# A change to a kernel

A Trainium2 kernel in raw Bass. Each change is traced through the code before it is run; then its result is given, and at the end why.

## The inputs

From the reference program:

~~~python
kernel_name = 'mk_macaron_d1_jaxref_r8_aeec90'
_drawn_inputs = setup_inputs
def setup_inputs(seed: int=0):
    np.random.seed(seed)
    _w = jnp.asarray
    def _L0_attn_setup():
        import jax, jax.numpy as jnp
        import numpy as np
        B, L, D, P = (4, 512, 128, 32)
        EPS = 1e-08
        def _feature_map(x):
            return jax.nn.elu(x) + 1.0
        key = jax.random.key(seed)
        kx, kq, kk, kv, kp = jax.random.split(key, 5)
        x = jax.random.normal(kx, (B, L, D), dtype=jnp.float32)
        scale = 1.0 / np.sqrt(D)
        Wq = jax.random.uniform(kq, (D, D), jnp.float32, -scale, scale)
        Wk = jax.random.uniform(kk, (D, D), jnp.float32, -scale, scale)
        Wv = jax.random.uniform(kv, (D, D), jnp.float32, -scale, scale)
        g = jax.random.normal(kp, (D, P), dtype=jnp.float32)
        proj, _ = jnp.linalg.qr(g, mode='reduced')
        return {'x': x, 'Wq': Wq, 'Wk': Wk, 'Wv': Wv, 'proj': proj}
    _L0_attn_in = _L0_attn_setup()
    def _L0_ffn_setup():
        import jax, jax.numpy as jnp
        import numpy as np
        D_MODEL = 128
        D_FF = 512
        N_EXPERTS = 4
        key = jax.random.key(seed)
        ks = jax.random.split(key, 8)
        s_in = 1.0 / np.sqrt(D_MODEL)
        s_ff = 1.0 / np.sqrt(D_FF)
        x = jax.random.normal(ks[0], (4, 256, D_MODEL), dtype=jnp.float32)
        W1 = jax.random.uniform(ks[1], (N_EXPERTS, D_MODEL, D_FF), jnp.float32, -s_in, s_in)
        b1 = jax.random.uniform(ks[2], (N_EXPERTS, D_FF), jnp.float32, -s_in, s_in)
        W2 = jax.random.uniform(ks[3], (N_EXPERTS, D_FF, D_MODEL), jnp.float32, -s_ff, s_ff)
        b2 = jax.random.uniform(ks[4], (N_EXPERTS, D_MODEL), jnp.float32, -s_ff, s_ff)
        Wg = jax.random.uniform(ks[5], (D_MODEL, N_EXPERTS), jnp.float32, -s_in, s_in)
        bg = jax.random.uniform(ks[6], (N_EXPERTS,), jnp.float32, -s_in, s_in)
        return {'x': x, 'W1': W1, 'b1': b1, 'W2': W2, 'b2': b2, 'Wg': Wg, 'bg': bg}
    _L0_ffn_in = _L0_ffn_setup()
    _d = {'L0_attn_x': _L0_attn_in['x'], 'L0_attn_Wq': _L0_attn_in['Wq'], 'L0_attn_Wk': _L0_attn_in['Wk'], 'L0_attn_Wv': _L0_attn_in['Wv'], 'L0_attn_proj': _L0_attn_in['proj'], 'L0_ffn_W1': _L0_ffn_in['W1'], 'L0_ffn_b1': _L0_ffn_in['b1'], 'L0_ffn_W2': _L0_ffn_in['W2'], 'L0_ffn_b2': _L0_ffn_in['b2'], 'L0_ffn_Wg': _L0_ffn_in['Wg'], 'L0_ffn_bg': _L0_ffn_in['bg']}
    _x0 = _d['L0_attn_x']
    _d['L0_attn_x'] = jax.random.normal(jax.random.fold_in(jax.random.key(seed), 1), (2, 2048, 128), dtype=_x0.dtype)
    del _x0
    return _d
def setup_inputs(seed=0):
    import zlib
    import numpy as np
    out = dict(_drawn_inputs(seed))
    spreads = {}
    factors = {}
    for name, (base, spread) in spreads.items():
        noise = np.random.default_rng([zlib.crc32(name.encode()), seed]).standard_normal(out[name].shape)
        drawn = base * np.exp(spread * noise) if base else spread * noise
        out[name] = jnp.asarray(drawn.astype(out[name].dtype))
    for name, factor in factors.items():
        out[name] = (out[name] * factor).astype(out[name].dtype)
    return out
~~~

## The kernel

This version passes the check below. Parts that the changes do not touch are left out, as marked.

~~~python
import concourse.bass as bass
from concourse import mybir
from contextlib import ExitStack
class Step:
    def __init__(self, j, k, turns16, bufs):
        self.j, self.k, self.turns16, self.bufs = j, k, turns16, bufs
    def plus(self, d):
        k = self.k + d
        return Step(self.j + d, k % self.bufs, self.turns16 + 16 * (k // self.bufs), self.bufs)
    def at_most(self, last):
        return not isinstance(self.j, int) or self.j <= last
def step_of(j, bufs):
    return Step(j, j % bufs, 16 * (j // bufs), bufs)
def run_steps(eng, head, loop_end, n, bufs, body, enter=None, before_loop=None):
    assert head % bufs == 0 and (loop_end - head) % bufs == 0
    shared = None
    for j in range(head):
        if enter and j % bufs == 0:
            shared = enter(j)
        body(step_of(j, bufs), shared)
    if before_loop:
        before_loop()
# ... lines 23 to 26 left out
    for j in range(loop_end, n):
        if enter and j % bufs == 0:
            shared = enter(j)
        body(step_of(j, bufs), shared)
def run_groups(eng, n, parts, before=None):
    most = max(lag for lag, _ in parts)
    loops = (n - 3) // 2
    def peeled(s):
        if before:
            before(s)
        for lag, body in parts:
            if 0 <= s - lag < n:
                body(step_of(s - lag, 2))
    for s in range(3):
        peeled(s)
    if before:
        before(3)
    with eng.Fori(3, 2 + 2 * loops, 2) as i:
        for u in range(2):
            st = Step(i + u, (1 + u) % 2, (i - 1) * 8 + 16 * ((1 + u) // 2), 2)
            for lag, body in parts:
                body(st.plus(-lag))
    for s in range(3 + 2 * loops, n + most):
        for lag, body in parts:
            if 0 <= s - lag < n:
                body(step_of(s - lag, 2))
class Stage:
    AHEAD = 2
    def __init__(self, sem):
        self.sem = sem
    def done(self, instruction):
        instruction.then_inc(self.sem, 1)
def need(eng, stage, j):
    if isinstance(j, int) and j < 0:
        return
    eng.wait_ge(stage.sem, j + 1 + Stage.AHEAD)
def build(nc, x, wq, wk, wv, proj, w1, b1, w2, b2, wg, bg, out):
    f32, bf16, i32 = mybir.dt.float32, mybir.dt.bfloat16, mybir.dt.int32
    ALU, ACT, AX = mybir.AluOpType, mybir.ActivationFunctionType, mybir.AxisListType
    P = 128
    B, L, D = x.shape
    TOKENS = B * L
    NE, _, F = w1.shape
    R = proj.shape[1]
    NC = F // P
    T0 = TOKENS // P
    T1 = T0 + NE - 1
    GS0, GS1 = 4, 5
    NG0, NG1 = T0 // GS0, T1 // GS1
    U = 4
    EW = F + NC
    EPS_LN, EPS_Z = 1e-5, 1e-8
    FAR = 2 * TOKENS
    BANK = 512
    assert D == P and T1 % GS1 == 0 and T0 % GS0 == 0 and B == 2 and B * R <= P
    x_rows = x.rearrange("b l d -> (b l) d").rearrange("(p t) d -> p t d", t=T0)
    out_rows = out.rearrange("b l d -> (b l) d")
    RW0, RW1 = 2 * D, 2 * D + 1
    rows0 = nc.dram_tensor("rows0", (TOKENS, RW0), f32, kind="Internal").ap()
    rows1 = nc.dram_tensor("rows1", (P * T1 + 1, RW1), f32, kind="Internal").ap()
    rows0_v = rows0.rearrange("(p t) c -> p t c", t=T0)
    rows1_v = rows1[0:P * T1, :].rearrange("(p t) c -> p t c", t=T1)
    with ExitStack() as ctx:
        def sb(name, shape, dt=f32):
            return ctx.enter_context(nc.sbuf_tensor(name, shape, dt))
        def pair(name, shape, dt=f32, n=2):
            return [sb(f"{name}{i}", shape, dt) for i in range(n)]
        def sem(name):
            return ctx.enter_context(nc.semaphore(name))
        def stages(prefix, names):
            return {n: Stage(sem(f"s_{prefix}_{n}")) for n in names.split()}
        W1 = sb("W1", [P, NE * EW])
        W2 = sb("W2", [P, NE * EW])
        B2 = sb("B2", [P, NE * EW])
        B1r = sb("B1r", [NE * NC, P])
        Wg = sb("Wg", [P, NE])
        Bg = sb("Bg", [P, NE])
        Wq = sb("Wq", [P, D])
        Wk = sb("Wk", [P, D])
        Wv = sb("Wv", [P, D])
        Pr = sb("Pr", [P, R])
        Wkq = sb("Wkq", [P, 2 * R])
# ... lines 109 to 117 left out
        lane_f = sb("lane_f", [P, T1])
# ... lines 119 to 124 left out
        X0 = sb("X0", [P, T0, D])
        X1 = sb("X1", [P, T1, D + 1])
        STATS = sb("STATS", [P, T1, 6])
        MR = sb("MR", [P, T1, 2])
        VE = sb("VE", [P, T1])
        QT = sb("QT", [B * R, T1 * P])
        DEN = sb("DEN", [P, T1])
        DENE = sb("DENE", [P, T1])
        Z = sb("Z", [P, T1])
        batch = sb("batch", [P, T1, B])
        xn = pair("xn", [P, GS1, D])
        XN = sb("XN", [P, T1, D])
        xnT = pair("xnT", [P, GS1 * P])
# ... lines 138 to 150 left out
        G = sb("G", [B * R, D])
        GT = sb("GT", [P, B * R])
        KV = sb("KV", [B * R, D])
# ... lines 154 to 156 left out
        AV = sb("AV", [P, T1, 3, T1], bf16)
        SL = sb("SL", [P, T1, P], bf16)
# ... lines 159 to 161 left out
        eq, pref, hot, hot2, where, where2, where3 = (
            sb(n, [P, NE, T1]) for n in ("eq", "pref", "hot", "hot2", "where", "where2", "where3"))
        top, first, filled, pos, posx, tile_f, gsum, ra, rb, rc, rd, empty = (
            sb(n, [P, T1]) for n in ("top", "first", "filled", "pos", "posx", "tile_f", "gsum", "ra", "rb", "rc", "rd",
                                     "empty"))
# ... lines 167 to 171 left out
        src = pair("src", [P, T1 + U], i32)
        g_in = pair("g_in", [P, RW1], n=U)
        g_idx = pair("g_idx", [P, 1], i32, n=U)
# ... lines 175 to 181 left out
        PA, PB, PC, PD = (ctx.enter_context(nc.psum_tensor(n, [P, 2 * BANK], f32)) for n in ("PA", "PB", "PC", "PD"))
        def bank(area, i, n):
            return area[:, BANK * i:BANK * i + n]
        PA_BANKS = [bank(PA, i, BANK) for i in range(2)]
        s_w = {n: sem("s_w_" + n) for n in ("w1", "w2", "b1", "b2", "wg", "bg", "wq", "wk", "wv", "pr")}
        HALF = T0 // 2
        s_xload = [sem(f"s_xload{i}") for i in range(2)]
        s_rows0x = sem("s_rows0x")
# ... lines 190 to 192 left out
        s_XN = [sem(f"s_XN{i}") for i in range(2)]
        s_padrow = sem("s_padrow")
        s_const = sem("s_const")
# ... lines 196 to 202 left out
        s_mid = sem("s_mid")
        s_midd = sem("s_midd")
        s_alone = {e.engine: sem(f"s_alone{n}")
                   for n, e in enumerate((nc.gpsimd, nc.vector, nc.tensor, nc.scalar, nc.sync))}
        s_rd = [sem(f"s_route_dve{f}") for f in range(2)]
        s_rp = [sem(f"s_route_pe{f}") for f in range(2)]
        l0 = stages("l0", "mr xn xT xTs mm lg")
        la = stages("la", "mr xn xT xTs mm kx feat km qm den gt qt qts")
        lb = stages("lb", "num x2 stat mean ve rstd nm nmr xn xT xTs mm lg")
        ffn = [stages(f"f{i}", "xT xTs w1e up hT res down out") for i in range(2)]
        s_idx = [sem(f"s_idx{i}") for i in range(2)]
        s_st = sem("s_st")
        s_gather = [[sem(f"s_gather{f}_{i}") for i in range(U)] for f in range(2)]
        s_scatter = [sem(f"s_scatter_{i}") for i in range(U)]
        block = ctx.enter_context(nc.Block())
        def alone(eng):
            eng.sem_inc(s_alone[eng.engine])
        def row(a, t, n=D):
            return a[:, bass.ds(t, 1), 0:n].rearrange("p a d -> p (a d)")
        def ln_variance(eng, f, piece, lo, hi):
            n = LN_STEPS * piece
            def did(i, wait=True):
                nonlocal n
                i.then_inc(s_ln[f], 1)
                n += 1
                if wait:
                    eng.wait_ge(s_ln[f], n)
# ... lines 230 to 237 left out
        LN_STEPS = 7
        def ln_rstd(eng, f, piece, gs, g0, g1):
            eng.wait_ge(s_ln[f], LN_STEPS * (piece + 1))
            for g in range(g0, g1):
                eng.tensor_tensor(MR[:, g * gs:(g + 1) * gs, 1], VE[:, g * gs:(g + 1) * gs], neghalf[:, 0:gs], ALU.pow)\
                   .then_inc(s_pow[f], 1)
        def ln_mr(eng, f, s, gs, st):
            eng.wait_ge(s_pow[f], st.j + 1)
            need(eng, s["xn"], st.j - 2)
            s["mr"].done(eng.tensor_copy(mr[st.k][:, 0:gs, :], MR[:, bass.ds(st.j * gs, gs), :]))
        def xn_free(eng, s, s_copied, st):
            need(eng, s["xT"], st.j - 2)
            if not (isinstance(st.j, int) and st.j < 2):
                eng.wait_ge(s_copied[st.k], st.turns16)
        def ln_norm(eng, X, s, s_copied, gs, st):
            k = st.k
            xn_free(eng, s, s_copied, st)
            need(eng, s["mr"], st.j)
            alone(eng)
            for t in range(gs):
                i = eng.tensor_scalar(xn[k][:, t, :], row(X, st.j * gs + t), mr[k][:, t, 0:1], mr[k][:, t, 1:2],
                                      ALU.subtract, ALU.mult)
            s["xn"].done(i)
        def ln_turn(eng, s, gs, areas, st):
            area = areas[st.k % len(areas)]
            need(eng, s["xn"], st.j)
            need(eng, s["xTs"], st.j - len(areas))
            alone(eng)
            for t in range(gs):
                i = eng.transpose(area[:, t * P:(t + 1) * P], xn[st.k][:, t, :], ident[:, :])
            s["xT"].done(i)
        def ln_copy(eng, s, gs, areas, st):
            area = areas[st.k % len(areas)]
            need(eng, s["xT"], st.j)
            need(eng, s["mm"], st.j - 2)
            s["xTs"].done(eng.activation(xnT[st.k][:, 0:gs * P], area[:, 0:gs * P], ACT.Copy))
        def gate_mm(eng, s, gs, st):
            need(eng, s["xTs"], st.j)
            need(eng, s["lg"], st.j - 2)
            for t in range(gs):
                i = eng.matmul(PB[:, BANK * st.k + t * NE:BANK * st.k + (t + 1) * NE], xnT[st.k][:, t * P:(t + 1) * P],
                               Wg[:, :], start=True, stop=True)
            s["mm"].done(i)
        def gate_add(eng, s, gs, st):
            need(eng, s["mm"], st.j)
            s["lg"].done(eng.tensor_tensor(lg[:, :, bass.ds(st.j * gs, gs)],
                                           bank(PB, st.k, gs * NE).rearrange("p (t e) -> p e t", e=NE),
                                           Bg[:, :].unsqueeze(2).to_broadcast([P, NE, gs]), ALU.add))
        SPLIT = 7
        AT = [{}, {}]
        def te(a, T):
            return a[:, :, 0:T].rearrange("p e t -> p t e")
        def route_dve(eng, f):
            T, n, at = (T0, T1)[f], [0], AT[f]
            def did(i, chain=True):
                i.then_inc(s_rd[f], 1)
                n[0] += 1
                if chain:
                    eng.wait_ge(s_rd[f], n[0])
            def reached(name):
                assert at[name] == n[0], (name, n[0])
            def over_e(a):
                return a[:, 0:T].unsqueeze(1).to_broadcast([P, NE, T])
            def wide(a):
                return a.unsqueeze(2).to_broadcast([P, T, T1])
            need(eng, (l0, lb)[f]["lg"], (NG0, NG1)[f] - 1)
            did(eng.tensor_reduce(top[:, 0:T], te(lg, T), AX.X, ALU.max))
            did(eng.tensor_tensor(eq[:, :, 0:T], lg[:, :, 0:T], over_e(top), ALU.is_ge))
            did(eng.scalar_tensor_tensor(out=pref[:, :, 0:T], in0=eq[:, :, 0:T], scalar=-8.0, in1=exp_no[:, :, 0:T],
                                         op0=ALU.mult, op1=ALU.add))
            did(eng.tensor_reduce(first[:, 0:T], te(pref, T), AX.X, ALU.min))
            did(eng.tensor_tensor(hot[:, :, 0:T], pref[:, :, 0:T], over_e(first), ALU.is_equal))
            h = hot
            if f:
# ... lines 312 to 338 left out
            did(eng.tensor_copy(pos_i[:, 0:T], p_[:, 0:T]))
            did(eng.tensor_scalar(tile_i[:, 0:T], pos_i[:, 0:T], 7, None, ALU.arith_shift_right), False)
            did(eng.tensor_scalar(slot_i[:, 0:T], pos_i[:, 0:T], P - 1, None, ALU.bitwise_and))
            did(eng.tensor_copy(tile_f[:, 0:T], tile_i[:, 0:T]), False)
            did(eng.tensor_copy(slot_b[:, 0:T], slot_i[:, 0:T]))
            a1 = AV[:, 0:T, 0, :]
            did(eng.tensor_tensor(a1, wide(tile_f[:, 0:T]), lane_f[:, :].unsqueeze(1).to_broadcast([P, T, T1]),
                                  ALU.is_equal))
            did(eng.tensor_scalar(AV[:, 0:T, 1, :], a1, part1[:, 0:1], None, ALU.mult), False)
            did(eng.tensor_tensor(AV[:, 0:T, 2, :], a1, wide(lane_f[:, 0:T]), ALU.mult), False)
            for c in range(0, T, SPLIT):
                w = min(SPLIT, T - c)
                did(eng.tensor_tensor(SL[:, c:c + w, :], slot_b[:, c:c + w].unsqueeze(2).to_broadcast([P, w, P]),
                                      lane_b[:, :].unsqueeze(1).to_broadcast([P, w, P]), ALU.is_equal), False)
                reached(f"slots{c // SPLIT}")
            for e in range(1, NE):
                did(eng.tensor_scalar(ge[:, e - 1, :], lane_f[:, :], tstart[:, e:e + 1], float(EW), ALU.is_ge, ALU.mult),
                    e == NE - 1)
            did(eng.tensor_tensor(gsum[:, :], ge[:, 0, :], ge[:, 1, :], ALU.add))
            did(eng.tensor_tensor(expert[f][:, 0:T1], gsum[:, :], ge[:, 2, :], ALU.add), False)
            eng.wait_ge(s_rp[f], 2)
            did(eng.tensor_copy(tab[:, :, :], PC[:, 0:2 * T1].rearrange("p (c t) -> p c t", t=T1)))
            did(eng.tensor_scalar(ra[:, :], tab[:, 0, :], -1.0, float(T), ALU.add, ALU.mult), False)
            did(eng.tensor_scalar(empty[:, :] if f == 0 else rd[:, :], tab[:, 0, :], 0.0, None, ALU.is_equal))
            if f == 0:
                did(eng.tensor_tensor(rb[:, :], ra[:, :], tab[:, 1, :], ALU.add))
                did(eng.tensor_scalar(src[0][:, 0:T1], rb[:, :], 0.0, None, ALU.max), False)
                reached("done")
                did(eng.scalar_tensor_tensor(out=rc[:, :], in0=empty[:, :], scalar=float(FAR), in1=rb[:, :],
                                             op0=ALU.mult, op1=ALU.add), False)
                did(eng.tensor_scalar(filled[:, :], empty[:, :], -1.0, 1.0, ALU.mult, ALU.add), False)
                did(eng.tensor_scalar(batch[:, :, 1], tab[:, 0, :], float(P // B + 1), None, ALU.is_ge))
                did(eng.tensor_copy(X1[:, :, D:D + 1].bitcast(i32).rearrange("p t a -> p (t a)"), rc[:, :]), False)
                did(eng.tensor_tensor(batch[:, :, 0], filled[:, :], batch[:, :, 1], ALU.subtract))
            else:
                did(eng.tensor_tensor(rb[:, :], ra[:, :], tab[:, 1, :], ALU.add), False)
                did(eng.tensor_scalar(rc[:, :], rd[:, :], float((P + 1) * T1), None, ALU.mult))
                did(eng.tensor_tensor(src[1][:, 0:T1], rb[:, :], rc[:, :], ALU.add))
                reached("done")
        def route_counts():
            for f, T in enumerate((T0, T1)):
                c = AT[f]
                c["hot"] = 6 + f
                slots = c["hot"] + 1 + 13 + f + 5 + 3
                for i in range(-(-T // SPLIT)):
                    c[f"slots{i}"] = slots + i + 1
                c["done"] = slots + -(-T // SPLIT) + (NE - 1) + 2 + 3 + (2 if f == 0 else 3)
        route_counts()
        def route_pe(eng, f):
            T = (T0, T1)[f]
            eng.wait_ge(s_rd[f], AT[f]["hot"])
            eng.matmul(PC[:, 0:NE * T], ones_b[:, :], hot_b[:, 0:NE * T], start=True, stop=True)
            eng.matmul(PC[:, BANK:BANK + NE * T], below_b[:, :], hot_b[:, 0:NE * T], start=True, stop=True)\
               .then_inc(s_rp[f], 1)
            for t in range(T):
                if t % SPLIT == 0:
                    eng.wait_ge(s_rd[f], AT[f][f"slots{t // SPLIT}"])
                i = eng.matmul(PC[:, 0:2 * T1], SL[:, t, :], AV[:, t, 1:3, :].rearrange("p c t -> p (c t)"),
                               start=(t == 0), stop=(t == T - 1))
            i.then_inc(s_rp[f], 1)
        def ffn_pool(eng, f):
            s, rows, RW = ffn[f], (rows0, rows1)[f], (RW0, RW1)[f]
            eng.wait_ge(s_rd[f], AT[f]["done"])
            if f == 0:
                eng.wait_ge(s_rows0x, 16)
                for k in range(2):
                    eng.wait_ge(s_rows0n[k], 16 * (NG0 // 2))
            else:
                eng.wait_ge(s_padrow, 16)
                eng.wait_ge(s_rows1x, 16 * NG1)
                for k in range(2):
                    eng.wait_ge(s_rows1n[k], 16 * ((NG1 + 1 - k) // 2))
            def gather(st):
                k = st.k
                need(eng, s["res"], st.j - U)
                alone(eng)
                eng.indirect_dma_start(out=g_in[k][:, 0:RW], out_offset=None, in_=rows,
                                       in_offset=bass.IndirectOffsetOnAxis(ap=g_idx[k][:, 0:1], axis=0))\
                   .then_inc(s_gather[f][k], 16)
            def scatter(st):
                k = st.k
                need(eng, s["out"], st.j)
                alone(eng)
                eng.indirect_dma_start(out=out_rows, out_offset=bass.IndirectOffsetOnAxis(ap=o_idx[k][:, 0:1], axis=0),
                                       in_=o_out[k][:, :], in_offset=None,
                                       bounds_check=TOKENS - 1, oob_is_err=False).then_inc(s_scatter[k], 16)
            eng.wait_ge(s_idx[f], U)
            if f == 0:
                run_steps(eng, U, T1 - T1 % U, T1, U, lambda st, _: gather(st))
                return
            LEAD = U + 2
            for j in range(LEAD):
                gather(step_of(j, U))
            def both(st, _):
                if st.at_most(T1 - 1 - LEAD):
                    gather(st.plus(LEAD))
                scatter(st)
            last = T1 - T1 % U - U
            run_steps(eng, U, last, T1, U, both)
            for k in range(U):
                eng.wait_ge(s_scatter[k], 16 * ((T1 - k + U - 1) // U))
        def experts_of(eng, f, j, n):
            _, values = nc.values_load_multi_w_load_instructions(
                expert[f][0:1, bass.ds(j, n)], engines=[eng.engine], min_val=0, max_val=(NE - 1) * EW,
                skip_runtime_bounds_check_because="DVE sums at most NE-1 comparisons times EW")
            return values
        def ffn_pe(eng, f):
            s = ffn[f]
            ln_at = (RW0, RW1)[f] - D
            if f == 0:
                eng.wait_ge(s_w["w1"], 16)
                eng.wait_ge(s_w["w2"], 16 * NE)
            eng.wait_ge(s_rd[f], AT[f]["done"])
            def turn_in(st):
                eng.wait_ge(s_gather[f][st.k], st.turns16 + 16)
                s["xT"].done(eng.transpose(bank(PD, st.k % 2, P), g_in[st.k][:, ln_at:ln_at + D], ident[:, :]))
# ... lines 455 to 469 left out
            def load(j):
                return experts_of(eng, f, j, min(U, T1 - j) if isinstance(j, int) else U)
# ... lines 472 to 483 left out
        def ffn_act(eng, f):
            s = ffn[f]
            def copy_in(st):
                need(eng, s["xT"], st.j)
                s["xTs"].done(eng.activation(hT_in[st.k % 2][:, :], bank(PD, st.k % 2, P), ACT.Copy))
            def gelu(st):
                need(eng, s["up"], st.j)
                for c in range(NC):
                    i = eng.activation(hT[st.k][:, c * P:(c + 1) * P],
                                       PA[:, BANK * (st.k % 2) + c * P:BANK * (st.k % 2) + (c + 1) * P], ACT.Gelu,
                                       bias=w1e[st.k][:, F + c:F + c + 1])
                s["hT"].done(i)
            copy_in(step_of(0, U))
            copy_in(step_of(1, U))
            gelu(step_of(0, U))
            copy_in(step_of(2, U))
            gelu(step_of(1, U))
            def body(st, _):
                if st.at_most(T1 - 4):
                    copy_in(st.plus(3))
                if st.at_most(T1 - 3):
                    gelu(st.plus(2))
            run_steps(eng, U, T1 - 3, T1, U, body)
        def ffn_dve(eng, f):
            s = ffn[f]
            def weights(st, e):
                s["w1e"].done(eng.tensor_copy(w1e[st.k][:, :], W1[:, bass.ds(e, EW)]))
# ... lines 511 to 528 left out
            def stat(j):
                need(eng, s["out"], j)
                alone(eng)
                eng.bn_stats(row(STATS, j, 6), row(X1, j)).then_inc(s_st, 1)
            def load(j):
                n = U + 1 if not isinstance(j, int) else min(U + 1, T1 - 3 - j)
                return experts_of(eng, f, j + 3, n) if n > 0 else None
            for j in range(U):
                eng.tensor_copy(g_idx[j][:, :], src[f][:, j:j + 1]).then_inc(s_idx[f], 1)
            e0 = experts_of(eng, f, 0, U)
            for j in range(U):
                weights(step_of(j, U), e0[j])
            for j in range(3):
                need(eng, s["xT"], j)
                residual(step_of(j, U), e0[j])
# ... lines 544 to 554 left out
        def masked(eng, o, c, st):
            m = batch[:, bass.ds(st.j * GS1, GS1), :].unsqueeze(3).to_broadcast([P, GS1, B, R])
            return eng.tensor_tensor(o[st.k][:, :, :].rearrange("p t (b r) -> p t b r", b=B),
                                     feat[st.k][:, :, c:c + R].unsqueeze(2).to_broadcast([P, GS1, B, R]), m, ALU.mult)
        def la_features(eng, st):
            k = st.k
            need(eng, la["kx"], st.j)
            need(eng, la["qm"], st.j - 2)
            la["feat"].done(eng.scalar_tensor_tensor(out=feat[k][:, :, :], in0=expo[k][:, :, :], scalar=1.0,
                                                     in1=relu[k][:, :, :], op0=ALU.min, op1=ALU.add))
            need(eng, la["gt"], st.j - 2)
            need(eng, la["feat"], st.j)
            alone(eng)
            la["km"].done(masked(eng, kmask, 0, st))
            la["den"].done(eng.tensor_reduce(DEN[:, bass.ds(st.j * GS1, GS1)], feat[k][:, :, R:2 * R], AX.X, ALU.add))
        def la_query_mask(eng, st):
            need(eng, la["feat"], st.j)
            need(eng, la["qt"], st.j - 2)
            alone(eng)
            la["qm"].done(masked(eng, qmask, R, st))
        def keep_xn(st):
            need(nc.sync, la["xn"], st.j)
            alone(nc.sync)
            nc.sync.dma_start(XN[:, bass.ds(st.j * GS1, GS1), :], xn[st.k][:, :, :]).then_inc(s_XN[st.k], 16)
        def la_sum(eng, st):
            k = st.k
            need(eng, la["km"], st.j)
            eng.wait_ge(s_XN[k], st.turns16 + 16)
            alone(eng)
            for t in range(GS1):
# ... lines 585 to 593 left out
        def la_mm(eng, st):
# ... lines 595 to 599 left out
            la["mm"].done(i)
        def la_act_q(eng, st):
            need(eng, la["qt"], st.j)
            alone(eng)
            la["qts"].done(eng.activation(QT[:, bass.ds(st.j * (GS1 * P), GS1 * P)], PD[0:B * R, 0:GS1 * P], ACT.Copy))
        def la_act_exp(eng, st):
            k = st.k
            need(eng, la["mm"], st.j)
            need(eng, la["feat"], st.j - 2)
            v = bank(PB, k, GS1 * 2 * R)
            eng.activation(relu[k][:, :, :].rearrange("p t c -> p (t c)"), v, ACT.Relu)
            la["kx"].done(eng.activation(expo[k][:, :, :].rearrange("p t c -> p (t c)"), v, ACT.Exp))
        def lb_queries(eng, st):
            need(eng, lb["num"], st.j - 2)
            alone(eng)
            eng.dma_start(qs[st.k][:, :], QT[:, bass.ds(st.j * (GS1 * P), GS1 * P)]).then_inc(s_qs[st.k], 16)
        def lb_rstd(eng, st):
            k = st.k
            need(eng, lb["mean"], st.j)
            need(eng, lb["xn"], st.j - 2)
            alone(eng)
            lb["ve"].done(eng.tensor_scalar(ve[k][:, :], mv[k][:, :, 1], EPS_LN, None, ALU.add))
            lb["nm"].done(eng.tensor_scalar(nmean[k][:, :], mv[k][:, :, 0], -1.0, None, ALU.mult))
            need(eng, lb["ve"], st.j)
            lb["rstd"].done(eng.tensor_tensor(rstd[k][:, :], ve[k][:, :], neghalf[:, 0:GS1], ALU.pow))
            need(eng, lb["nm"], st.j)
            need(eng, lb["rstd"], st.j)
            lb["nmr"].done(eng.tensor_tensor(nmr[k][:, :], nmean[k][:, :], rstd[k][:, :], ALU.mult))
        def lb_num(eng, st):
            eng.wait_ge(s_qs[st.k], st.turns16 + 16)
            need(eng, lb["x2"], st.j - 2)
            alone(eng)
            for t in range(GS1):
                i = eng.matmul((PC, PD)[st.k][:, t * P:(t + 1) * P], qs[st.k][:, t * P:(t + 1) * P], KV[:, :],
                               start=True, stop=True)
            lb["num"].done(i)
# ... lines 636 to 654 left out
        def lb_norm(eng, st):
            k = st.k
            need(eng, lb["nmr"], st.j)
            xn_free(eng, lb, s_rows1n, st)
            alone(eng)
            for t in range(GS1):
                i = eng.activation(xn[k][:, t, :], row(X1, st.j * GS1 + t), ACT.Identity,
                                   bias=nmr[k][:, t:t + 1], scale=rstd[k][:, t:t + 1])
            lb["xn"].done(i)
        def ahead(eng, s, names):
            for n in names.split():
                for _ in range(Stage.AHEAD):
                    eng.sem_inc(s[n].sem)
        @block.sync
        def _(eng):
            for i in range(2):
                eng.dma_start(X0[:, i * HALF:(i + 1) * HALF, :], x_rows[:, i * HALF:(i + 1) * HALF, :])\
                   .then_inc(s_xload[i], 16)
            eng.dma_start(Wg[:, :], wg).then_inc(s_w["wg"], 16)
            eng.dma_start(Bg[:, :], bg.unsqueeze(0).to_broadcast([P, NE])).then_inc(s_w["bg"], 16)
            for n, t, a in (("wq", Wq, wq), ("wk", Wk, wk), ("wv", Wv, wv), ("pr", Pr, proj)):
                eng.dma_start(t[:, :], a).then_inc(s_w[n], 16)
            eng.dma_start(B1r[:, :], b1.rearrange("e (c p) -> (e c) p", p=P)).then_inc(s_w["b1"], 16)
            for i in range(2):
                eng.wait_ge(s_xload[i], 16)
            eng.dma_start(rows0_v[:, :, 0:D], X0[:, :, :]).then_inc(s_rows0x, 16)
            def store0(st):
                need(eng, l0["xn"], st.j)
                alone(eng)
                eng.dma_start(rows0_v[:, bass.ds(st.j * GS0, GS0), D:2 * D], xn[st.k][:, 0:GS0, :])\
                   .then_inc(s_rows0n[st.k], 16)
            run_groups(eng, NG0, [(0, store0)])
            eng.wait_ge(s_const, 9)
            eng.dma_start(rows1[P * T1:P * T1 + 1, :], padrow[:, :]).then_inc(s_padrow, 16)
            def store1x(st):
                need(eng, lb["x2"], st.j)
                alone(eng)
                eng.dma_start(rows1_v[:, bass.ds(st.j * GS1, GS1), 0:D + 1], X1[:, bass.ds(st.j * GS1, GS1), :])\
                   .then_inc(s_rows1x, 16)
            def store1n(st):
                need(eng, lb["xn"], st.j)
                alone(eng)
                eng.dma_start(rows1_v[:, bass.ds(st.j * GS1, GS1), D + 1:RW1],
                              xn[st.k][:, :, :]).then_inc(s_rows1n[st.k], 16)
            run_groups(eng, NG1, [(0, keep_xn)])
            need(eng, la["qts"], NG1 - 1)
            run_groups(eng, NG1, [(0, lambda st: lb_queries(eng, st)), (2, store1x), (3, store1n)])
        @block.gpsimd
        def _(eng):
            ahead(eng, la, "qm")
            ahead(eng, lb, "ve rstd nm nmr")
            eng.memset(ident[:, :], 0.0).then_inc(s_const, 1)
            eng.memset(below[:, :], -1.0).then_inc(s_const, 1)
            eng.memset(neghalf[:, :], -0.5).then_inc(s_const, 1)
            eng.memset(padrow[:, :], 0.0).then_inc(s_const, 1)
            eng.wait_ge(s_const, 4)
            eng.affine_select(out=ident[:, :], in_=ident[:, :], compare_op=ALU.not_equal, fill=1.0, base=0,
                              pattern=[[-1, P]], channel_multiplier=1).then_inc(s_const, 1)
            eng.affine_select(out=below[:, :], in_=below[:, :], compare_op=ALU.is_ge, fill=0.0, base=0,
                              pattern=[[-1, P]], channel_multiplier=1).then_inc(s_const, 1)
            eng.iota(lane_i[:, :], pattern=[[1, P]], base=0, channel_multiplier=0).then_inc(s_const, 1)
            eng.iota(part_i[:, :], pattern=[[1, 1]], base=1, channel_multiplier=1).then_inc(s_const, 1)
            eng.iota(padrow[:, D:D + 1].bitcast(i32), pattern=[[0, 1]], base=FAR, channel_multiplier=0)\
               .then_inc(s_const, 1)
            eng.iota(exp_no_i[:, :, :], pattern=[[1, NE], [0, T1]], base=0, channel_multiplier=0).then_inc(s_const, 1)
            for i in range(2):
                ln_rstd(eng, 0, i, GS0, i * NG0 // 2, (i + 1) * NG0 // 2)
            ffn_pool(eng, 0)
            ln_rstd(eng, 1, 0, GS1, 0, NG1)
            run_groups(eng, NG1, [(0, lambda st: la_query_mask(eng, st))])
            run_groups(eng, NG1, [(0, lambda st: lb_rstd(eng, st))])
            ffn_pool(eng, 1)
        @block.vector
        def _(eng):
            ahead(eng, l0, "mr xn lg")
            ahead(eng, la, "mr xn feat km den")
            ahead(eng, lb, "x2 stat mean lg")
            for f in range(2):
                ahead(eng, ffn[f], "w1e res out")
            eng.wait_ge(s_const, 10)
            eng.memset(ones_b[:, :], 1.0).then_inc(s_constd, 1)
            eng.memset(zeros[:, :], 0.0).then_inc(s_constd, 1)
            for f in range(2):
                eng.memset(src[f][:, T1:T1 + U], 0).then_inc(s_constd, 1)
                eng.memset(expert[f][:, T1:T1 + U], 0).then_inc(s_constd, 1)
            eng.tensor_copy(below_b[:, :], below[:, :]).then_inc(s_constd, 1)
            eng.tensor_copy(lane_b[:, :], lane_i[:, :]).then_inc(s_constd, 1)
            eng.tensor_copy(lane_f[:, :], lane_i[:, 0:T1]).then_inc(s_constd, 1)
            eng.tensor_copy(part1[:, :], part_i[:, :]).then_inc(s_constd, 1)
            eng.tensor_copy(exp_no[:, :, :], exp_no_i[:, :, :]).then_inc(s_constd, 1)
            for i in range(2):
                eng.wait_ge(s_xload[i], 16)
                for t in range(i * HALF, (i + 1) * HALF):
                    eng.bn_stats(STATS[:, t, :], X0[:, t, :]).then_inc(s_st, 1)
                eng.wait_ge(s_st, (i + 1) * HALF)
                ln_variance(eng, 0, i, i * HALF, (i + 1) * HALF)
            eng.wait_ge(s_w["bg"], 16)
            run_groups(eng, NG0, [(0, lambda st: ln_mr(eng, 0, l0, GS0, st)),
                                  (1, lambda st: ln_norm(eng, X0, l0, s_rows0n, GS0, st)),
                                  (3, lambda st: gate_add(eng, l0, GS0, st))])
            route_dve(eng, 0)
            eng.wait_ge(s_w["w1"], 16)
            eng.wait_ge(s_w["b2"], 16)
            b2v = B2[:, :].rearrange("p (e f) -> p e f", e=NE)[:, :, 0:D]
            eng.tensor_scalar(b2v, b2v, 0.5, None, ALU.mult).then_inc(s_foldd, 1)
            eng.wait_ge(s_fold, 1)
            eng.tensor_copy(Wkq[:, :], PD[:, 0:2 * R]).then_inc(s_foldd, 1)
            eng.tensor_copy(WvT[:, :], PD[:, BANK:BANK + D]).then_inc(s_foldd, 1)
            eng.tensor_copy(W1[:, :].rearrange("p (e f) -> p e f", e=NE)[:, :, F:EW],
                            PD[:, 2 * R:2 * R + NE * NC].rearrange("p (e c) -> p e c", e=NE)).then_inc(s_foldd, 1)
            eng.wait_ge(s_foldd, 4)
            ffn_dve(eng, 0)
            eng.wait_ge(s_st, T0 + T1)
            ln_variance(eng, 1, 0, 0, T1)
            run_groups(eng, NG1, [(0, lambda st: ln_mr(eng, 1, la, GS1, st)), (3, lambda st: la_features(eng, st)),
                                  (1, lambda st: ln_norm(eng, X1, la, s_XN, GS1, st))])
            need(eng, la["gt"], NG1 - 1)
            eng.tensor_copy(G[:, :], PC[0:B * R, 0:D]).then_inc(s_midd, 1)
            need(eng, la["den"], NG1 - 1)
            eng.tensor_scalar(DENE[:, :], DEN[:, :], EPS_Z, None, ALU.add).then_inc(s_midd, 1)
            eng.wait_ge(s_midd, 2)
            eng.reciprocal(Z[:, :], DENE[:, :]).then_inc(s_midd, 1)
            eng.wait_ge(s_mid, 1)
            eng.tensor_copy(GT[:, :], bank(PC, 1, B * R)).then_inc(s_midd, 1)
            eng.wait_ge(s_mid, 2)
            eng.tensor_copy(KV[:, :], PC[0:B * R, 0:D]).then_inc(s_midd, 1)
            eng.wait_ge(s_midd, 5)
            run_groups(eng, NG1, [(0, lambda st: lb_x2(eng, st)), (3, lambda st: gate_add(eng, lb, GS1, st))])
            route_dve(eng, 1)
            ffn_dve(eng, 1)
        @block.tensor
        def _(eng):
            ahead(eng, l0, "xT mm")
            ahead(eng, la, "xT mm gt qt")
            ahead(eng, lb, "num xT mm")
            for f in range(2):
                ahead(eng, ffn[f], "xT up down")
            eng.wait_ge(s_const, 10)
            eng.wait_ge(s_constd, 11)
            eng.wait_ge(s_w["wg"], 16)
            run_groups(eng, NG0, [(0, lambda st: ln_turn(eng, l0, GS0, PA_BANKS, st)),
                                  (1, lambda st: gate_mm(eng, l0, GS0, st))])
            for n in ("wq", "wk", "wv", "pr", "b1"):
                eng.wait_ge(s_w[n], 16)
            eng.matmul(PD[:, 0:R], Wk[:, :], Pr[:, :], start=True, stop=True)
            eng.matmul(PD[:, R:2 * R], Wq[:, :], Pr[:, :], start=True, stop=True)
            eng.transpose(PD[:, BANK:BANK + D], Wv[:, :], ident[:, :])
            eng.transpose(PD[:, 2 * R:2 * R + NE * NC], B1r[:, :], ident[0:NE * NC, 0:NE * NC]).then_inc(s_fold, 1)
            route_pe(eng, 0)
            eng.wait_ge(s_foldd, 4)
            ffn_pe(eng, 0)
            need(eng, ffn[0]["out"], T1 - 1)
            eng.matmul(PC[0:B * R, 0:D], zeros[:, 0:B * R], zeros[:, 0:D], start=True, stop=False)
            run_groups(eng, NG1, [(1, lambda st: la_mm(eng, st)), (0, lambda st: ln_turn(eng, la, GS1, [PA], st)),
                                  (3, lambda st: la_sum(eng, st))])
            eng.wait_ge(s_midd, 1)
            eng.transpose(bank(PC, 1, B * R), G[:, :], ident[0:B * R, 0:B * R]).then_inc(s_mid, 1)
            eng.wait_ge(s_midd, 4)
            eng.matmul(PC[0:B * R, 0:D], GT[:, :], WvT[:, :], start=True, stop=True).then_inc(s_mid, 1)
            eng.wait_ge(s_midd, 5)
            run_groups(eng, NG1, [(0, lambda st: lb_num(eng, st)), (3, lambda st: gate_mm(eng, lb, GS1, st)),
                                  (2, lambda st: ln_turn(eng, lb, GS1, [PA], st))])
            route_pe(eng, 1)
            ffn_pe(eng, 1)
        @block.scalar
        def _(eng):
            ahead(eng, l0, "xTs")
            ahead(eng, la, "xTs kx qts")
            ahead(eng, lb, "xn xTs")
            for f in range(2):
                ahead(eng, ffn[f], "xTs hT")
            w1_v, w2_v, b2_v = (a[:, :].rearrange("p (e f) -> p e f", e=NE) for a in (W1, W2, B2))
            eng.wait_ge(s_xload[0], 16)
            eng.dma_start(w1_v[:, :, 0:F], w1.rearrange("e d f -> d e f")).then_inc(s_w["w1"], 16)
            for e in range(NE):
                eng.dma_start(w2_v[:, e, 0:F].rearrange("p (c d) -> p c d", c=NC),
                              w2[e, :, :].rearrange("(c p) d -> p c d", p=P)).then_inc(s_w["w2"], 16)
            eng.dma_start(b2_v[:, :, 0:D], b2.unsqueeze(0).to_broadcast([P, NE, D])).then_inc(s_w["b2"], 16)
            def warm_up(function):
                eng.activation(warm[:, :], neghalf[:, 0:1], function).then_inc(s_warm, 1)
            eng.wait_ge(s_const, 4)
            run_groups(eng, NG0, [(0, lambda st: ln_copy(eng, l0, GS0, PA_BANKS, st))])
            warm_up(ACT.Gelu)
            ffn_act(eng, 0)
            warm_up(ACT.Exp)
            run_groups(eng, NG1, [(1, lambda st: la_act_exp(eng, st)), (3, lambda st: la_act_q(eng, st)),
                                  (0, lambda st: ln_copy(eng, la, GS1, [PA], st))])
            run_groups(eng, NG1, [(0, lambda st: lb_norm(eng, st)),
                                  (1, lambda st: ln_copy(eng, lb, GS1, [PA], st))])
            warm_up(ACT.Gelu)
            ffn_act(eng, 1)
_INS = ['L0_attn_x', 'L0_attn_Wq', 'L0_attn_Wk', 'L0_attn_Wv', 'L0_attn_proj',
        'L0_ffn_W1', 'L0_ffn_b1', 'L0_ffn_W2', 'L0_ffn_b2', 'L0_ffn_Wg', 'L0_ffn_bg']
def kernel(**inputs):
# ... lines 849 to 854 left out
    for name in _INS:
        a = _np.ascontiguousarray(inputs[name])
        arrays[f"in_{name}_dram"] = a
        args.append(nc.dram_tensor(f"in_{name}_dram", a.shape, _mybir.dt.from_np(a.dtype), kind="ExternalInput").ap())
    shape = arrays["in_L0_attn_x_dram"].shape
    args.append(nc.dram_tensor("out_0_dram", shape, _mybir.dt.float32, kind="ExternalOutput").ap())
# ... lines 861 to 864 left out
~~~

## The check

Each version is built for the chip and then run in the instruction-level simulator with its race detector on. The run must end, and the outputs must be finite and agree with the reference within bounds. A version can fail by a data race, a semaphore race, a deadlock, NaN or inf, wrong values, a read of memory that it has not written, or a refusal by the build. The simulator fills memory that was never written with NaN and refuses most reads of bytes that still belong to an earlier tile.

## Change 1, to the kernel above

~~~diff
--- before.py
+++ after.py
@@ -75,6 +75,7 @@
     NG0, NG1 = T0 // GS0, T1 // GS1
     U = 4
     EW = F + NC
+    WG = 96
     EPS_LN, EPS_Z = 1e-5, 1e-8
     FAR = 2 * TOKENS
     BANK = 512
@@ -99,7 +100,7 @@
         W2 = sb("W2", [P, NE * EW])
         B2 = sb("B2", [P, NE * EW])
         B1r = sb("B1r", [NE * NC, P])
-        Wg = sb("Wg", [P, NE])
+        Wg = sb("Wg", [P, WG])
         Bg = sb("Bg", [P, NE])
         Wq = sb("Wq", [P, D])
         Wk = sb("Wk", [P, D])
@@ -206,6 +207,7 @@
                    for n, e in enumerate((nc.gpsimd, nc.vector, nc.tensor, nc.scalar, nc.sync))}
         s_rd = [sem(f"s_route_dve{f}") for f in range(2)]
         s_rp = [sem(f"s_route_pe{f}") for f in range(2)]
+        s_rpool = [sem(f"s_route_pool{f}") for f in range(2)]
         l0 = stages("l0", "mr xn xT xTs mm lg")
         la = stages("la", "mr xn xT xTs mm kx feat km qm den gt qt qts")
         lb = stages("lb", "num x2 stat mean ve rstd nm nmr xn xT xTs mm lg")
@@ -275,18 +277,24 @@
             need(eng, s["xTs"], st.j)
             need(eng, s["lg"], st.j - 2)
             for t in range(gs):
-                i = eng.matmul(PB[:, BANK * st.k + t * NE:BANK * st.k + (t + 1) * NE], xnT[st.k][:, t * P:(t + 1) * P],
+                i = eng.matmul(PB[:, BANK * st.k + t * WG:BANK * st.k + (t + 1) * WG], xnT[st.k][:, t * P:(t + 1) * P],
                                Wg[:, :], start=True, stop=True)
             s["mm"].done(i)
         def gate_add(eng, s, gs, st):
             need(eng, s["mm"], st.j)
             s["lg"].done(eng.tensor_tensor(lg[:, :, bass.ds(st.j * gs, gs)],
-                                           bank(PB, st.k, gs * NE).rearrange("p (t e) -> p e t", e=NE),
+                                           bank(PB, st.k, gs * WG).rearrange("p (t e) -> p e t", e=WG)[:, 0:NE, :],
                                            Bg[:, :].unsqueeze(2).to_broadcast([P, NE, gs]), ALU.add))
         SPLIT = 7
         AT = [{}, {}]
         def te(a, T):
             return a[:, :, 0:T].rearrange("p e t -> p t e")
+        def wide(a, T):
+            return a[:, 0:T].unsqueeze(2).to_broadcast([P, T, T1])
+        def route_pool(eng, f):
+            T = (T0, T1)[f]
+            eng.wait_ge(s_rd[f], AT[f]["tile"])
+            eng.tensor_tensor(AV[:, 0:T, 2, :], AV[:, 0:T, 0, :], wide(lane_f, T), ALU.mult).then_inc(s_rpool[f], 1)
         def route_dve(eng, f):
             T, n, at = (T0, T1)[f], [0], AT[f]
             def did(i, chain=True):
@@ -296,10 +304,11 @@
                     eng.wait_ge(s_rd[f], n[0])
             def reached(name):
                 assert at[name] == n[0], (name, n[0])
+            def first_rows():
+                for j in range(U):
+                    eng.tensor_copy(g_idx[j][:, :], src[f][:, j:j + 1]).then_inc(s_idx[f], 1)
             def over_e(a):
                 return a[:, 0:T].unsqueeze(1).to_broadcast([P, NE, T])
-            def wide(a):
-                return a.unsqueeze(2).to_broadcast([P, T, T1])
             need(eng, (l0, lb)[f]["lg"], (NG0, NG1)[f] - 1)
             did(eng.tensor_reduce(top[:, 0:T], te(lg, T), AX.X, ALU.max))
             did(eng.tensor_tensor(eq[:, :, 0:T], lg[:, :, 0:T], over_e(top), ALU.is_ge))
@@ -342,10 +351,10 @@
             did(eng.tensor_copy(tile_f[:, 0:T], tile_i[:, 0:T]), False)
             did(eng.tensor_copy(slot_b[:, 0:T], slot_i[:, 0:T]))
             a1 = AV[:, 0:T, 0, :]
-            did(eng.tensor_tensor(a1, wide(tile_f[:, 0:T]), lane_f[:, :].unsqueeze(1).to_broadcast([P, T, T1]),
+            did(eng.tensor_tensor(a1, wide(tile_f, T), lane_f[:, :].unsqueeze(1).to_broadcast([P, T, T1]),
                                   ALU.is_equal))
+            reached("tile")
             did(eng.tensor_scalar(AV[:, 0:T, 1, :], a1, part1[:, 0:1], None, ALU.mult), False)
-            did(eng.tensor_tensor(AV[:, 0:T, 2, :], a1, wide(lane_f[:, 0:T]), ALU.mult), False)
             for c in range(0, T, SPLIT):
                 w = min(SPLIT, T - c)
                 did(eng.tensor_tensor(SL[:, c:c + w, :], slot_b[:, c:c + w].unsqueeze(2).to_broadcast([P, w, P]),
@@ -362,8 +371,9 @@
             did(eng.tensor_scalar(empty[:, :] if f == 0 else rd[:, :], tab[:, 0, :], 0.0, None, ALU.is_equal))
             if f == 0:
                 did(eng.tensor_tensor(rb[:, :], ra[:, :], tab[:, 1, :], ALU.add))
-                did(eng.tensor_scalar(src[0][:, 0:T1], rb[:, :], 0.0, None, ALU.max), False)
+                did(eng.tensor_scalar(src[0][:, 0:T1], rb[:, :], 0.0, None, ALU.max))
                 reached("done")
+                first_rows()
                 did(eng.scalar_tensor_tensor(out=rc[:, :], in0=empty[:, :], scalar=float(FAR), in1=rb[:, :],
                                              op0=ALU.mult, op1=ALU.add), False)
                 did(eng.tensor_scalar(filled[:, :], empty[:, :], -1.0, 1.0, ALU.mult, ALU.add), False)
@@ -375,11 +385,13 @@
                 did(eng.tensor_scalar(rc[:, :], rd[:, :], float((P + 1) * T1), None, ALU.mult))
                 did(eng.tensor_tensor(src[1][:, 0:T1], rb[:, :], rc[:, :], ALU.add))
                 reached("done")
+                first_rows()
         def route_counts():
             for f, T in enumerate((T0, T1)):
                 c = AT[f]
                 c["hot"] = 6 + f
-                slots = c["hot"] + 1 + 13 + f + 5 + 3
+                c["tile"] = c["hot"] + 1 + 13 + f + 5 + 1
+                slots = c["tile"] + 1
                 for i in range(-(-T // SPLIT)):
                     c[f"slots{i}"] = slots + i + 1
                 c["done"] = slots + -(-T // SPLIT) + (NE - 1) + 2 + 3 + (2 if f == 0 else 3)
@@ -390,6 +402,7 @@
             eng.matmul(PC[:, 0:NE * T], ones_b[:, :], hot_b[:, 0:NE * T], start=True, stop=True)
             eng.matmul(PC[:, BANK:BANK + NE * T], below_b[:, :], hot_b[:, 0:NE * T], start=True, stop=True)\
                .then_inc(s_rp[f], 1)
+            eng.wait_ge(s_rpool[f], 1)
             for t in range(T):
                 if t % SPLIT == 0:
                     eng.wait_ge(s_rd[f], AT[f][f"slots{t // SPLIT}"])
@@ -533,8 +546,6 @@
             def load(j):
                 n = U + 1 if not isinstance(j, int) else min(U + 1, T1 - 3 - j)
                 return experts_of(eng, f, j + 3, n) if n > 0 else None
-            for j in range(U):
-                eng.tensor_copy(g_idx[j][:, :], src[f][:, j:j + 1]).then_inc(s_idx[f], 1)
             e0 = experts_of(eng, f, 0, U)
             for j in range(U):
                 weights(step_of(j, U), e0[j])
@@ -610,6 +621,8 @@
             eng.activation(relu[k][:, :, :].rearrange("p t c -> p (t c)"), v, ACT.Relu)
             la["kx"].done(eng.activation(expo[k][:, :, :].rearrange("p t c -> p (t c)"), v, ACT.Exp))
         def lb_queries(eng, st):
+            need(eng, la["qts"], st.j)
+            alone(eng)
             need(eng, lb["num"], st.j - 2)
             alone(eng)
             eng.dma_start(qs[st.k][:, :], QT[:, bass.ds(st.j * (GS1 * P), GS1 * P)]).then_inc(s_qs[st.k], 16)
@@ -670,21 +683,22 @@
             for i in range(2):
                 eng.dma_start(X0[:, i * HALF:(i + 1) * HALF, :], x_rows[:, i * HALF:(i + 1) * HALF, :])\
                    .then_inc(s_xload[i], 16)
-            eng.dma_start(Wg[:, :], wg).then_inc(s_w["wg"], 16)
+            eng.wait_ge(s_const, 5)
+            eng.dma_start(Wg[:, 0:NE], wg).then_inc(s_w["wg"], 16)
             eng.dma_start(Bg[:, :], bg.unsqueeze(0).to_broadcast([P, NE])).then_inc(s_w["bg"], 16)
             for n, t, a in (("wq", Wq, wq), ("wk", Wk, wk), ("wv", Wv, wv), ("pr", Pr, proj)):
                 eng.dma_start(t[:, :], a).then_inc(s_w[n], 16)
             eng.dma_start(B1r[:, :], b1.rearrange("e (c p) -> (e c) p", p=P)).then_inc(s_w["b1"], 16)
             for i in range(2):
                 eng.wait_ge(s_xload[i], 16)
-            eng.dma_start(rows0_v[:, :, 0:D], X0[:, :, :]).then_inc(s_rows0x, 16)
             def store0(st):
                 need(eng, l0["xn"], st.j)
                 alone(eng)
                 eng.dma_start(rows0_v[:, bass.ds(st.j * GS0, GS0), D:2 * D], xn[st.k][:, 0:GS0, :])\
                    .then_inc(s_rows0n[st.k], 16)
             run_groups(eng, NG0, [(0, store0)])
-            eng.wait_ge(s_const, 9)
+            eng.dma_start(rows0_v[:, :, 0:D], X0[:, :, :]).then_inc(s_rows0x, 16)
+            eng.wait_ge(s_const, 10)
             eng.dma_start(rows1[P * T1:P * T1 + 1, :], padrow[:, :]).then_inc(s_padrow, 16)
             def store1x(st):
                 need(eng, lb["x2"], st.j)
@@ -697,7 +711,6 @@
                 eng.dma_start(rows1_v[:, bass.ds(st.j * GS1, GS1), D + 1:RW1],
                               xn[st.k][:, :, :]).then_inc(s_rows1n[st.k], 16)
             run_groups(eng, NG1, [(0, keep_xn)])
-            need(eng, la["qts"], NG1 - 1)
             run_groups(eng, NG1, [(0, lambda st: lb_queries(eng, st)), (2, store1x), (3, store1n)])
         @block.gpsimd
         def _(eng):
@@ -707,7 +720,8 @@
             eng.memset(below[:, :], -1.0).then_inc(s_const, 1)
             eng.memset(neghalf[:, :], -0.5).then_inc(s_const, 1)
             eng.memset(padrow[:, :], 0.0).then_inc(s_const, 1)
-            eng.wait_ge(s_const, 4)
+            eng.memset(Wg[:, :], 0.0).then_inc(s_const, 1)
+            eng.wait_ge(s_const, 5)
             eng.affine_select(out=ident[:, :], in_=ident[:, :], compare_op=ALU.not_equal, fill=1.0, base=0,
                               pattern=[[-1, P]], channel_multiplier=1).then_inc(s_const, 1)
             eng.affine_select(out=below[:, :], in_=below[:, :], compare_op=ALU.is_ge, fill=0.0, base=0,
@@ -719,10 +733,12 @@
             eng.iota(exp_no_i[:, :, :], pattern=[[1, NE], [0, T1]], base=0, channel_multiplier=0).then_inc(s_const, 1)
             for i in range(2):
                 ln_rstd(eng, 0, i, GS0, i * NG0 // 2, (i + 1) * NG0 // 2)
+            route_pool(eng, 0)
             ffn_pool(eng, 0)
             ln_rstd(eng, 1, 0, GS1, 0, NG1)
             run_groups(eng, NG1, [(0, lambda st: la_query_mask(eng, st))])
             run_groups(eng, NG1, [(0, lambda st: lb_rstd(eng, st))])
+            route_pool(eng, 1)
             ffn_pool(eng, 1)
         @block.vector
         def _(eng):
@@ -731,7 +747,7 @@
             ahead(eng, lb, "x2 stat mean lg")
             for f in range(2):
                 ahead(eng, ffn[f], "w1e res out")
-            eng.wait_ge(s_const, 10)
+            eng.wait_ge(s_const, 11)
             eng.memset(ones_b[:, :], 1.0).then_inc(s_constd, 1)
             eng.memset(zeros[:, :], 0.0).then_inc(s_constd, 1)
             for f in range(2):
@@ -789,7 +805,7 @@
             ahead(eng, lb, "num xT mm")
             for f in range(2):
                 ahead(eng, ffn[f], "xT up down")
-            eng.wait_ge(s_const, 10)
+            eng.wait_ge(s_const, 11)
             eng.wait_ge(s_constd, 11)
             eng.wait_ge(s_w["wg"], 16)
             run_groups(eng, NG0, [(0, lambda st: ln_turn(eng, l0, GS0, PA_BANKS, st)),
@@ -812,8 +828,8 @@
             eng.wait_ge(s_midd, 4)
             eng.matmul(PC[0:B * R, 0:D], GT[:, :], WvT[:, :], start=True, stop=True).then_inc(s_mid, 1)
             eng.wait_ge(s_midd, 5)
-            run_groups(eng, NG1, [(0, lambda st: lb_num(eng, st)), (3, lambda st: gate_mm(eng, lb, GS1, st)),
-                                  (2, lambda st: ln_turn(eng, lb, GS1, [PA], st))])
+            run_groups(eng, NG1, [(0, lambda st: lb_num(eng, st)), (2, lambda st: ln_turn(eng, lb, GS1, [PA], st)),
+                                  (3, lambda st: gate_mm(eng, lb, GS1, st))])
             route_pe(eng, 1)
             ffn_pe(eng, 1)
         @block.scalar
@@ -837,8 +853,9 @@
             warm_up(ACT.Gelu)
             ffn_act(eng, 0)
             warm_up(ACT.Exp)
-            run_groups(eng, NG1, [(1, lambda st: la_act_exp(eng, st)), (3, lambda st: la_act_q(eng, st)),
-                                  (0, lambda st: ln_copy(eng, la, GS1, [PA], st))])
+            run_groups(eng, NG1, [(1, lambda st: la_act_exp(eng, st)),
+                                  (0, lambda st: ln_copy(eng, la, GS1, [PA], st)),
+                                  (3, lambda st: la_act_q(eng, st))])
             run_groups(eng, NG1, [(0, lambda st: lb_norm(eng, st)),
                                   (1, lambda st: ln_copy(eng, lb, GS1, [PA], st))])
             warm_up(ACT.Gelu)
~~~

### Trace

1. The diff, hunk by hunk.
   - `WG = 96` is added and `Wg` grows to [128, 96].
   - Semaphores `s_rpool[0..1]` are added.
   - `gate_mm`/`gate_add` use a stride of 96 columns in `PB`.
   - `wide(a, T)` is hoisted. `route_pool` writes `AV[..,2,..]` on gpsimd.
   - `first_rows` moves the `g_idx` copies into `route_dve`, and the `src[0]` op becomes chained.
   - The `AT` counts change, and `route_pe` waits on `s_rpool`.
   - `ffn_dve` loses its copies.
   - `lb_queries` waits on `la["qts"]` per group, replacing one wait for the last group.
   - The `Wg` load waits for `s_const` 5. The `rows0x` store moves after `store0`. Constant waits shift by one.
   - Part order changes in tensor's lb groups and scalar's la groups.

2. Sizes: T0=32, T1=35, GS0=4, GS1=5, NG0=8, NG1=7. Gate outputs: group slot 0, t=4 ends at column 480. Slot 1 ends at 512+480=992 of 1024. No output crosses a 512-column bank. Each matmul has start and stop set, so clearing bits of the bank loses no open sum (the Trainium skill's "PSUM — Partial Sum Buffer": `first_mm` clears bits, not data). `gate_add` views [P, 96, gs], takes rows 0:4, and so reads columns t*96+e, the true logits. Reuse of a slot is held by `need(eng, s["lg"], st.j - 2)`.

3. Who writes `Wg[:, 4:96]`? `eng.memset(Wg[:, :], 0.0)` does, as the fifth increment of `s_const`. Can the memset land over the load? gpsimd waits at 5 before issuing a sixth producer, so 5 means exactly the five memsets. The load sits behind `eng.wait_ge(s_const, 5)`. tensor waits for 11 and for `s_w["wg"]` 16 before reading. Both halves are ordered.

4. The other constants. Order is now ident 1, below 2, neghalf 3, padrow 4, Wg 5, selects 6 and 7, lane_i 8, part_i 9, padrow iota 10, exp_no_i 11. sync's 10 reaches the padrow iota. vector's and tensor's 11 cover all. scalar still waits for 4 and reads `neghalf`, the third; the increments come from one engine whose queue the Trainium skill calls strict FIFO, so a fourth count cannot be reached without the third memset. gpsimd reads `neghalf` and writes `padrow` again only after its own wait for 5.

5. Counts in `route_dve`, f=0: `hot`=6, tile = 6+1+13+0+5+1 = 26, slots = 27. The old slots value was 28, with a1 and two products. One product has gone, so 27 is a1 plus one. Chunks of 7 over T=32 give 5, so slots0..4 = 28..32. Then 3 `ge`, 2 sums, 3 table ops, 2 ops: done = 42. For f=1: hot=7, tile=28, slots=29, 5 chunks, done = 29+5+3+2+3+3 = 45, matching rb, rc, src. Part of `route_dve` is left out, but its share is unchanged in the formula, and `reached` asserts the rest.

6. `route_pool` reads `AV[..,0,..]` after `s_rd[f]` ≥ tile, which a1 itself brings. It also reads `lane_f`, written by vector with `s_constd`. Is that ordered to gpsimd? tensor waits for `s_constd` 11 before the l0 groups. vector's `gate_add` waits for `mm` from tensor. gpsimd waits for vector's a1 after that. The chain is complete. The operands are all SBUF, a multiply of two inputs, legal on gpsimd. Products are at most 34, exact in bf16.

7. Does vector's `AV[..,1,..]` write meet gpsimd's `AV[..,2,..]` write? At t, element ranges are [105t+35, 105t+70) and [105t+70, 105t+105), disjoint. Both engines only read plane 0. tensor reads plane 1 behind slots0 (28 > 27) and plane 2 behind `eng.wait_ge(s_rpool[f], 1)`.

8. Second use of `AV`: vector's f=1 a1 could overwrite plane 0 under gpsimd's f=0 read. vector passed `eng.wait_ge(s_rp[f], 2)` for f=0, raised by tensor after `s_rpool[0]`. The same chain covers tensor's reads.

9. Cycle check: vector waits for `s_rp` 2, tensor for `s_rpool`, gpsimd for tile, and vector raises tile before that wait. For f=1 gpsimd first finishes seven `lb_rstd`, whose `mean` inputs belong to groups before `route_dve(eng, 1)`. No instruction there waits on route 1.

10. `first_rows` reads `src[f][:, 0:4]`. With f=0 the write is now chained, so the wait for 42 precedes the copies; with f=1 it was already chained. Four increments satisfy `s_idx` U=4. Starting f=0 gathers earlier only touches `rows0`, `g_in` and `g_idx`; `ffn_pool` still waits for `s_rows0x` 16 and 16*4 on each `s_rows0n`. For f=1, the f=0 gathers that read `g_idx` ended before tensor's `s_gather` waits and hence before `xT` reached vector. Later ops wait on `s_rd`, whose count is unaffected by `s_idx` increments. `residual` is partly left out and is not changed.

11. `lb_queries` group j copies QT columns 640j..640j+640, written by `la_act_q` j, which raises `qts` to j+3. `need` waits for j+1+2. First: 3. Middle, j=3 in the loop: 6. Last, j=6: 9. The first two writes of `qs` have no `num` wait and may now run during la; no printed line uses `qs` before `lb_num`, though some allocations and bodies are left out. Later groups of `QT` are disjoint columns.

12. scalar's la order at step s is exp(s-1), copy(s), act_q(s-3). copy(s) needs turn(s), which needs `xn`(s) and `xTs`(s-1). vector's ln_norm(s) follows la_features(s-2), needing kx(s-2) from scalar step s-1, gt(s-4) from tensor step s-1, and qm(s-4). None needs act_q(s-3). If the unseen `la_sum`(s-4) waits for the previous `qts`, that is s-5, scalar step s-2. `PD` reads remain behind `qt`.

13. tensor's lb order at step s is num(s), turn(s-2), gate(s-3). turn(s-2) needs `xTs`(s-3), whose copy needs xT(s-3) and mm(s-5), both earlier. It also needs `xn`(s-2), which depends on x2(s-2) in vector step s-2, ahead of gate_add(s-3) in vector step s. So turn does not wait for the gate now behind it. Loop trips i=3 and 5 cover steps 3..6, and steps 7..9 drain in the same order. `xnT[k]` rewriting by copy(j+2) still waits for mm(j).

14. The moved `rows0x` store reads `X0`, which no later printed line writes, and follows both `s_xload` waits. Its columns 0:128 are disjoint from store0's 128:256. sync's early wait depends only on gpsimd memsets, which wait for nothing.

15. Weighing: no fault is found on the printed lines. The riskiest new access is gpsimd's write of `AV[..,2,..]`, read by tensor and closed by `eng.wait_ge(s_rpool[f], 1)`. Next is the early `qs` copy, closed by `need(eng, la["qts"], st.j)`. A pass is expected, with leftover risk in the omitted bodies.

Verdict before the run: it passes the check (chance of passing: 91 in 100).

### Result

The version failed with a data race.

~~~text
PsumBankConflict: PSUM bank conflict (core 0): PE WRITE(PD) and the earlier Activation READ(PD) both use PSUM bank 6, partitions 0-31, and nothing orders them: the earlier instruction is Activation instruction #219 and engine PE is only synchronized with Activation instructions through #218.
Prior Instruction I-4021 : ACT Activation out=[dt.float32@QT_set+3840:[[4480, 64], [1, 640]]] in=[dt.float32@PD_set:[[1024, 64], [1, 640]], 0, 1, 0] func=ActivationFunctionType.Copy  update:S[s_la_qts]++1
Current Instruction I-3177 :  PE Matmult out=[dt.float32@PD_set:[[1024, 128], [1, 128]]] in=[dt.float32@KV_set:[[128, 64], [1, 128]], dt.float32@qs1_set:[[640, 64], [1, 128]]] start_tensor_calc=True stop_tensor_calc=True tile_size=(64, 128) tile_position=(0, 0) 
~~~

## Trying a fix

The message pairs two uses of PSUM bank 6, the first bank of PD. The earlier read writes QT from column 3840, which is 6*640, so it is la_act_q for group 6. The write takes qs1 and KV, so it is lb_num for an odd group; group 1 is the first without that order. Change 1 removed sync's `need(eng, la["qts"], NG1 - 1)`, which had held every query load, and so num(1), behind that read. Now s_qs for group 1 proves only qts(1), and `s_midd` 5 does not cover act_q(6). PE must wait for the last qts before its lb groups. A wait there keeps sync's early query loads; restoring sync's wait would not. PC is already covered: the KV copy out of it raises `s_midd` to 5.

~~~diff
--- before.py
+++ after.py
@@ -829,4 +829,5 @@
             eng.matmul(PC[0:B * R, 0:D], GT[:, :], WvT[:, :], start=True, stop=True).then_inc(s_mid, 1)
             eng.wait_ge(s_midd, 5)
+            need(eng, la["qts"], NG1 - 1)
             run_groups(eng, NG1, [(0, lambda st: lb_num(eng, st)), (2, lambda st: ln_turn(eng, lb, GS1, [PA], st)),
                                   (3, lambda st: gate_mm(eng, lb, GS1, st))])
~~~

The wait is for 6+1+2 = 9 on `la["qts"]`: two advance counts and seven copies. Reaching it puts every la read of PD before any lb_num write. It cannot close a cycle, because act_q(6) needs only qt(6), which tensor raises in its earlier la groups, and scalar runs that copy before lb_norm. No increment follows the ninth. The remaining risk is a second fault in the lb groups or in route 1, which the first failure hid. Chance of passing: 87 in 100.

The patched version passed the check.

The run confirms that tensor's wait for the last `qts` orders the reported pair, and no second fault showed in the simulator; the patched version was not run on a chip. The patch cures the fault and keeps the per-group query loads. It gives up the overlap of `lb_num` group 0, which writes `PC`, with the last read of `PD`. A wait in front of group 1's matmuls would also do. The line in which tensor raises `qt` is left out; that it stands in the la groups is inferred from tensor's `ahead(eng, la, "xT mm gt qt")`, and the pass agrees with it.

## Why change 1 failed

Two engines on one bank and quadrant need ordering: the rule is the message's and that of the Trainium skill's "PSUM — Partial Sum Buffer". Before the change, sync's single wait for the last group gave that order through `s_qs`, besides guarding `QT`. The page says the chip does not arbitrate, so an overlap raises `PSUM_COLLISION` and can corrupt the read. Whether these two overlap in time on a chip is not run.

The trace in hindsight. Step 11 stopped short. It counted the new `qts` waits correctly (3, 6, 9) but tested them only against `QT` and `qs`: "Later groups of `QT` are disjoint columns." It did not list what else the removed wait protected downstream.

Step 12 added "`PD` reads remain behind `qt`". That orders a read after the write it consumes, but says nothing of the next writer, which needs the reverse order.

The printed code showed the gap. `lb_num` itself waits only for `s_qs[st.k]` and `lb["x2"]`, and for group 1 the second wait would concern group -1, where `need` returns without a wait. Following `s_qs[1]` back gives `qts` ≥ 4, against the 9 needed. Step 13 walked tensor's lb parts for deadlock and for the reuse of `xnT`, and left this bank unvisited.

Step 15 is the false one: it found no fault on the printed lines and expected a pass. The wait it named for the early `qs` copy, `need(eng, la["qts"], st.j)`, covers the copy's read of `QT`, not the `PD` write that the copy releases.

To carry over. When one wait for the last group is split into per-group waits, list every buffer that engines downstream of it reuse, PSUM banks included, and recheck that each new writer still follows the last reader of the earlier phase.
